# A change to a kernel

A Trainium2 kernel in raw Bass. Each change is traced through the code before it is run; then its result is given, and at the end why.

## The kernel

This version passes the check below. Parts that the changes do not touch are left out, as marked.

~~~python
import concourse.bass as bass
from concourse import mybir
from contextlib import ExitStack
def attention_moe_layer(nc, tokens, wq, wk, wv, wo, w_gates, rms_w, Wg, W1, b1, W11, b11, W2, b2,
                        Ws1, bs1, Ws11, bs11, Ws2, bs2, out):
    f32, f32r, bf16 = mybir.dt.float32, mybir.dt.float32r, mybir.dt.bfloat16
    i32, u32 = mybir.dt.int32, mybir.dt.uint32
    ALU, ACT, X = mybir.AluOpType, mybir.ActivationFunctionType, mybir.AxisListType.X
    P = 128
    N, D = tokens.shape[1], tokens.shape[2]
    HEADS, DH = wq.shape[0], wq.shape[2]
    E, H = W1.shape[0], W1.shape[2]
    HS = Ws1.shape[1]
    NT = N // P
    PAIRS = HEADS // 2
    BANK = 512
    BT = BANK // P
    NC = N // BANK
    TOPK = 2
# ... lines 20 to 22 left out
    SLOT_TILES = TOPK * N // P + E
    REGION = N // P
    SORTED = (E + 1) * N
    HALF = NT // 2
    XB = 6
    WB = 3
    YB = 4
    IDS = 8
    UPB = UP + UP // P
    WALL = UPB + HB * D
    GT8 = P // E
    RMS_EPS = 2.0 ** -23
    LN_EPS = 1e-5
# ... lines 36 to 38 left out
    chunks = [[(c, min(BANK, (t + 1) * P - c * BANK)) for c in range(t // BT + 1)] for t in ORDER]
    GROUPS = 2 * sum(len(c) for c in chunks)
    PROJECTIONS = 3 * NC
    FILLS = GROUPS + PROJECTIONS
    KQ_FILLS = PROJECTIONS - NC
    FREED = FILLS - NC
    RING = 4
# ... lines 46 to 51 left out
        return first[s, h] + len(chunks[s])
    last_use = [max(s for s in range(NT) if ORDER[s] // BT >= c) for c in range(NC)]
    project_at = {NT: [(K, 3), (K, 2), (K, 1), (K, 0)], NT + 1: [(Q, 3), (Q, 2), (Q, 1), (Q, 0), (V, 3)],
                  NT + 2: [(V, 2), (V, 1), (V, 0)]}
# ... lines 56 to 61 stand in the diff
        n = len(chunks[s])
        cut = n // 2 if n > 2 else 0
        return [(a, b) for a, b in ((0, cut), (cut, n)) if b > a]
    PLACE = {"scores": -0.15, "turn": 1.0, "times_v": 0.77, "times_wo": 0.6, "project": 0.0}
    ACT_LAG = {"scores": 0.1, "turn": -0.3, "times_v": -0.15, "project": -0.3}
    DVE_LAG = {"turn": -0.2, "times_v": -0.4, "times_wo": 0.2}
    def pair_units(last, lag):
        placed = []
        for s in range(NT + 3):
# ... lines 71 to 81 left out
            for k, units in enumerate(stages):
                for i, x in enumerate(units):
# ... lines 84 to 92 left out
    def ahead(units, after, x):
        at = units.index(after) + 1
        return units[:at] + [x] + units[at:]
    START = [("project", w, 0, c, 0) for c in range(NC) for w in (K, Q)] + [("project", V, 0, c, 0) for c in range(NC)]
# ... lines 97 to 113 left out
    long_rows = {x: n for n, x in enumerate((s, h) for s in range(NT) if len(chunks[s]) > 1 for h in range(2))}
    ROWS = len(long_rows)
    def numbered(units, stages):
        return {x: n for n, x in enumerate(x for x in units if x[0] in stages)}
# ... lines 118 to 120 left out
    high_of = {x: n for n, x in enumerate(x for x in PE_UNITS[0] if x[0] == "project" and x[1] != V)}
    start_high_of = {x: n for n, x in enumerate(x for x in START if x[1] != V)}
# ... lines 123 to 127 left out
    with ctx:
        def sb(name, shape, dt, stack=ctx):
            return stack.enter_context(nc.sbuf_tensor(name, shape, dt))
        def sem(name):
            return ctx.enter_context(nc.semaphore(name))
        x_acc = sb("x_acc", [P, NT, D], f32)
        ws_up = sb("ws_up", [P, 2, HS], f32)
        ws_down = sb("ws_down", [P, SB, D], f32)
        wq_sb = sb("wq_sb", [P, HEADS, DH], f32)
        wk_sb = sb("wk_sb", [P, HEADS, DH], f32)
        wv_sb = sb("wv_sb", [P, HEADS * DH], f32)
        wo_sb = sb("wo_sb", [P, PAIRS, D], f32)
        wgate_sb = sb("wgate_sb", [P, HEADS], f32)
# ... lines 141 to 147 stand in the diff
        b2_pad = sb("b2_pad", [P, GT8, D], f32)
        bs_col = sb("bs_col", [P, 2, SB], f32)
        bs2_pad = sb("bs2_pad", [P, GT8, D], f32)
        ie = sb("ie", [P, NT, E], f32)
        it = sb("it", [1, SLOT_TILES, E], f32)
        region = sb("region", [P, E], f32)
        it1 = sb("it1", [1, SLOT_TILES], f32)
        counts = [sb(f"counts{k}", [P, E, HALF + 1], f32) for k in range(2)]
        ones_row = sb("ones_row", [P, E], f32)
        carry = sb("carry", [P, E, HALF + 1], f32)
# ... lines 158 to 161 left out
        mv = sb("mv", [P, NT, 2], f32)
        rstd = sb("rstd", [P, 2, NT], f32)
        shift = sb("shift", [P, NT], f32)
        attn = ExitStack()
        tT = sb("tT", [P, N], f32, attn)
        wkq_p = sb("wkq_p", [P, 2, P], f32, attn)
        q_hl = [sb(f"q_hl{h}", [P, N], f32r, attn) for h in range(2)]
        k_h = [sb(f"k_h{h}", [P, N], f32r, attn) for h in range(2)]
        k_l = [sb(f"k_l{h}", [P, N], f32r, attn) for h in range(2)]
        v_sb = sb("v_sb", [P, NT, P], f32, attn)
        probs = [[sb(f"probs{b}{h}", [P, N], f32, attn) for h in range(2)] for b in range(2)]
        xn = probs[0][0][:, :].rearrange("p (n d) -> p n d", d=D)
        probsT = [[sb(f"probsT{b}{h}", [P, NT, P], f32, attn) for h in range(2)] for b in range(2)]
        wo_p = sb("wo_p", [P, D], f32, attn)
        outT = [[sb(f"outT{b}{h}", [P, P], f32, attn) for h in range(2)] for b in range(2)]
        gate1 = sb("gate1", [P, NT, HEADS], f32, attn)
        cmin = sb("cmin", [P, 2, NC], f32, attn)
        nmax = sb("nmax", [P, 2 * NT], f32, attn)
        rsum = sb("rsum", [P, 2 * NT], f32, attn)
# ... lines 181 to 192 stand in the diff
        idx8 = sb("idx8", [P, NT, 8], u32, moe)
        idxf = sb("idxf", [P, TOPK, NT], f32, moe)
        hot = sb("hot", [P, TOPK, NT, E], f32, moe)
        routed = sb("routed", [P, NT * E], bf16, moe)
        rank = sb("rank", [P, NT, E], f32, moe)
        before = [sb(f"before{k}", [P, E, HALF + 1], f32, moe) for k in range(2)]
        cnt_i = sb("cnt_i", [P, E], i32, moe)
        tiles_n = sb("tiles_n", [P, E], f32, moe)
        tiles_end = sb("tiles_end", [P, E], f32, moe)
        picked = sb("picked", [P, TOPK, NT, E], f32, moe)
        slot_f = sb("slot_f", [P, TOPK, NT], f32, moe)
        slot = sb("slot", [P, TOPK, NT], u32, moe)
        past = sb("past", [1, SLOT_TILES, E], f32, moe)
        gaps = sb("gaps", [P, E], f32, moe)
        row_f = sb("row_f", [1, SLOT_TILES], f32, moe)
        row_i = sb("row_i", [1, SLOT_TILES], i32, moe)
        exp_f = sb("exp_f", [1, SLOT_TILES], f32, moe)
        exp_i = sb("exp_i", [1, SLOT_TILES], i32, moe)
        gated = sb("gated", [P, 2, NT, E], f32, moe)
        gat = sb("gat", [P, 4, NT], f32, moe)
# ... lines 213 to 227 stand in the diff
        ps_s = [bank(f"ps_s{i}") for i in range(RING)]
        ps_t = [bank(f"ps_t{i}") for i in range(2)]
        ps_o = [bank(f"ps_o{i}") for i in range(2)]
        def up_bank(n, a):
            return ((ps_s[1], ps_s[2]), (ps_s[3], ps_o[1]))[n % 2][a]
        def logit_bank(c):
            return ps_s[0] if c in (n0, n1) else ps_o[0]
        def count_bank(i):
            return (ps_s[0], ps_o[0])[i]
        def x_bank(i):
            return (ps_s[3], ps_s[2], ps_t[1], ps_t[0])[i]
        x_in = [sem(f"x_in{c}") for c in range(NC)]
        start_w, w_in, wo_in, gw_in = sem("start_w"), sem("w_in"), sem("wo_in"), sem("gw_in")
        moe_in, shw_in, b2_set, b2_in = sem("moe_in"), sem("shw_in"), sem("b2_set"), sem("b2_in")
        gated_ready, gT_psum, gT_ready = sem("gated_ready"), sem("gT_psum"), sem("gT_ready")
        out_done = sem("out_done")
        zero_set, zfill, consts, ident_set = sem("zero_set"), sem("zfill"), sem("consts"), sem("ident_set")
        pool_step = sem("pool_step")
        dve_step, act_step = sem("dve_step"), sem("act_step")
        bcol_in = sem("bcol_in")
        ms_ready, std_ready, rms_ready, xn_ready, xnT_ready, tT_ready = (sem(n) for n in (
            "ms_ready", "std_ready", "rms_ready", "xn_ready", "xnT_ready", "tT_ready"))
        z_ready, ez_ready, gate_ready = sem("z_ready"), sem("ez_ready"), sem("gate_ready")
        pair_w, pair_wo, k_twice, v_ready = (sem(n) for n in ("pair_w", "pair_wo", "k_twice", "v_ready"))
        fill, freed, high = sem("fill"), sem("freed"), sem("high")
        row_max, exp_done = sem("row_max"), sem("exp_done")
        turned, moved0, moved1 = sem("turned"), sem("moved0"), sem("moved1")
        pv_done, out_ready, wo_done, acc_done = sem("pv_done"), sem("out_ready"), sem("wo_done"), sem("acc_done")
        loop_step, gated_sum = sem("loop_step"), sem("gated_sum")
        var_ready, ln_rstd, x1_ready = sem("var_ready"), sem("ln_rstd"), sem("x1_ready")
        x1T_psum, x1T_ready = sem("x1T_psum"), sem("x1T_ready")
        lg_psum, gate_diff, gate_tanh = sem("lg_psum"), sem("gate_diff"), sem("gate_tanh")
        routed_ready, count_psum, slots_ready, expert_ready = (sem(n) for n in (
            "routed_ready", "count_psum", "slots_ready", "expert_ready"))
        table_ready = sem("table_ready")
        scattered, rows_ready = sem("scattered"), sem("rows_ready")
# ... lines 264 to 270 stand in the diff
        w_ready = sem("w_ready")
        y_out = [sem(f"y_out{b}") for b in range(YB)]
# ... lines 273 to 279 stand in the diff
        block = ctx.enter_context(nc.Block())
        @block.sync
        def _(sp):
            for s in (wo_done, pv_done, turned, freed, moved0, moved1, out_ready, acc_done):
                sp.sem_inc(s, ONE)
            for c in range(NC):
                sp.dma_start(x_acc[:, c * BT:(c + 1) * BT, :],
                             tokens[0, c * BANK:(c + 1) * BANK, :].rearrange("(n p) d -> p n d", p=P)).then_inc(x_in[c], 16)
# ... lines 288 to 298 left out
            def k_across(unit, highs, frees):
                c = unit[3]
                cols = slice(c * BANK, (c + 1) * BANK)
                for k_part, part_ready, count in ((k_h, high, highs + 1), (k_l, freed, frees + 1)):
                    sp.wait_ge(part_ready, count)
                    for h in range(2):
                        rows, other = slice(h * DH, (h + 1) * DH), slice((1 - h) * DH, (2 - h) * DH)
                        sp.dma_start(k_part[h][other, cols].bitcast(f32),
                                     k_part[h][rows, cols].bitcast(f32)).then_inc(k_twice, 16)
# ... lines 308 to 311 left out
            for k in range(GT8):
                sp.dma_start(b2_pad[k * E:(k + 1) * E, k, :], b2).then_inc(b2_in, 16)
                sp.dma_start(bs2_pad[k * E:(k + 1) * E, k, :],
                             bs2.rearrange("(a d) -> a d", a=1).to_broadcast([E, D])).then_inc(b2_in, 16)
# ... lines 316 to 319 left out
            sp.dma_start(ws_up[:, 1, :], Ws11).then_inc(shw_in, 16)
            sp.dma_start(ws_down[:, :, :], Ws2.rearrange("(m p) d -> p m d", p=P)).then_inc(shw_in, 16)
            sp.wait_ge(zero_set, 2)
            view = x_sorted.rearrange("(g n p) d -> g p n d", p=P, n=BT)
# ... lines 324 to 330 stand in the diff
                    if x[:2] == ("project", K):
                        k_across(x, p * KQ_FILLS + (KQ_FILLS + high_of[x]),
                                 p * FREED + (KQ_FILLS + fill_of[x] + ONE))
                if p == 0:
                    empty_groups(range(groups // 2, groups))
# ... lines 336 to 342 stand in the diff
            sp.dma_start(w_all[:, :, H:UP], W11.rearrange("e d h -> d e h")).then_inc(moe_in, 16)
            for m in range(HB):
                sp.dma_start(w_all[:, :, UPB + m * D:UPB + (m + 1) * D],
                             W2[:, m * P:(m + 1) * P, :].rearrange("e p d -> p e d")).then_inc(moe_in, 16)
            with nc.allow_non_contiguous_dma("a column of biases of each block of hidden values, 16 KB"):
                for a, b in enumerate((b1, b11)):
# ... lines 349 to 353 left out
            def load_rows(r):
                sp.load(regs[r % 2], row_i[0:1, r * IDS:(r + 1) * IDS])
                first_rows[r % 2][:] = [sp.snap(reg, min_val=0, max_val=SORTED - P) for reg in regs[r % 2]]
            sp.wait_ge(table_ready, 1)
            load_rows(0)
            sp.wait_ge(scattered, 16 * TOPK * NT)
            for n in range(SLOT_TILES):
                if n % IDS == 1 and n // IDS + 1 < SLOT_TILES // IDS:
                    load_rows(n // IDS + 1)
                if n >= XB:
                    sp.wait_ge(xgT_psum, n - XB + 1)
                    sp.wait_ge(row_noted, n - XB + 1)
                at = first_rows[n // IDS % 2][n % IDS]
# ... lines 367 to 382 stand in the diff
            nc.gpsimd.memset(mask[:, :], 0.0).then_inc(pool_step, 1)
            nc.gpsimd.memset(tri_b[:, :], 1.0).then_inc(pool_step, 1)
            nc.gpsimd.memset(ones_b[:, :], 1.0).then_inc(consts, 1)
            nc.gpsimd.memset(b2_pad[:, :, :], 0.0).then_inc(b2_set, 1)
            nc.gpsimd.memset(bs2_pad[:, :, :], 0.0).then_inc(b2_set, 1)
            nc.gpsimd.memset(zeros[:, :], 0.0).then_inc(zero_set, 1)
# ... lines 389 to 391 left out
            nc.gpsimd.iota(empty_row[:, :], pattern=[[P, SORTED // P]], base=TOPK * N,
                           channel_multiplier=1).then_inc(zero_set, 1)
            pool.wait_ge(pool_step, 3)
            nc.gpsimd.affine_select(out=ident[:, :], in_=ident[:, :], compare_op=ALU.not_equal, fill=1.0,
                                    base=0, pattern=[[-1, P]], channel_multiplier=1).then_inc(ident_set, 1)
            nc.gpsimd.affine_select(out=mask[:, BANK - P:BANK], in_=mask[:, BANK - P:BANK], compare_op=ALU.is_ge,
                                    fill=MASKED, base=0, pattern=[[-1, P]], channel_multiplier=1).then_inc(consts, 1)
            nc.gpsimd.affine_select(out=tri_b[:, :], in_=tri_b[:, :], compare_op=ALU.is_gt, fill=0.0,
                                    base=0, pattern=[[1, P]], channel_multiplier=-1).then_inc(consts, 1)
            pool.wait_ge(w_in, 48)
            pool.wait_ge(wo_in, 16)
            def project_weights(p):
                for n, w in enumerate((wk_sb, wq_sb)):
                    nc.gpsimd.tensor_copy(wkq_p[:, n, :].rearrange("d (a e) -> d a e", a=2),
                                          w[:, bass.ds(p * 2, 2), :]).then_inc(pair_w, 1)
            def out_weights(p):
                nc.gpsimd.tensor_copy(wo_p[:, :], wo_sb[:, bass.ds(p, 1), :]
                                      .rearrange("d a e -> d (a e)")).then_inc(pair_wo, 1)
            out_weights(0)
            nc.gpsimd.iota(ie[:, :, :], pattern=[[0, NT], [1, E]], base=0, channel_multiplier=0,
                           allow_small_or_imprecise_dtypes=True).then_inc(route_consts, 1)
            nc.gpsimd.iota(it[:, :, :], pattern=[[1, SLOT_TILES], [0, E]], base=0, channel_multiplier=0,
                           allow_small_or_imprecise_dtypes=True).then_inc(route_consts, 1)
            nc.gpsimd.iota(it1[:, :], pattern=[[1, SLOT_TILES]], base=0, channel_multiplier=0,
                           allow_small_or_imprecise_dtypes=True).then_inc(route_consts, 1)
            nc.gpsimd.iota(region[:, :], pattern=[[REGION, E]], base=0, channel_multiplier=0,
                           allow_small_or_imprecise_dtypes=True).then_inc(route_consts, 1)
            nc.gpsimd.iota(counts[0][:, :, 0], pattern=[[N, E]], base=0, channel_multiplier=0,
# ... lines 420 to 425 left out
            def row_scale(i):
                cols = slice(NORM_ORDER[i] * BT, (NORM_ORDER[i] + 1) * BT)
                pool.wait_ge(var_ready, i + 1)
                nc.gpsimd.tensor_tensor(rstd[:, 0, cols], rstd[:, 1, cols], halves[:, cols], ALU.pow).then_inc(ln_rstd, 1)
            def gated_sums(p):
                for s in range(NT):
# ... lines 432 to 436 left out
                    nc.gpsimd.tensor_tensor(rden[:, s % 4, :], rsum[:, 2 * s:2 * s + 2],
                                            gate1[:, ORDER[s], bass.ds(p * 2, 2)], ALU.mult).then_inc(gated_sum, 1)
            for p in range(PAIRS - 1):
# ... lines 440 to 444 left out
                if p == 0:
                    pool.wait_ge(b2_in, 16 * 2 * GT8)
                    nc.gpsimd.tensor_tensor(b2_pad[:, :, :], b2_pad[:, :, :], bs2_pad[:, :, :], ALU.add).then_inc(b2_summed, 1)
            gated_sums(PAIRS - 1)
            row_scale(1)
# ... lines 450 to 461 stand in the diff
                        nc.gpsimd.indirect_dma_start(
                            out=x_sorted, out_offset=bass.IndirectOffsetOnAxis(ap=slot[:, k, t:t + 1], axis=0),
                            in_=rows[k][:, t, :], in_offset=None).then_inc(scattered, 16)
                    if i == 0 and t == tiles[0]:
# ... lines 466 to 472 stand in the diff
                if n + 4 < SLOT_TILES:
                    note_row(n + 4)
# ... lines 475 to 482 stand in the diff
                _, w, _, c, _ = unit
                act.wait_ge(fill, fills + 1)
                if w == V:
                    if p is not None:
                        act.wait_ge(pv_done, p * NT + (ONE + last_use[c] + 1))
                    nc.scalar.activation(v_sb[:, c * BT:(c + 1) * BT, :].rearrange("p n e -> p (n e)"),
                                         ps_s[n % RING][:, :], ACT.Copy).then_inc(v_ready, 1)
                else:
                    for h in range(2):
                        rows = slice(h * DH, (h + 1) * DH)
                        ins = nc.scalar.activation((k_h, q_hl)[w][h][rows, c * BANK:(c + 1) * BANK],
                                                   ps_s[n % RING][rows, :], ACT.Copy)
                    ins.then_inc(high, 1)
            for i in range(NC + 2):
                if i < NC:
                    cols = slice(i * BT, (i + 1) * BT)
                    act.wait_ge(ms_ready, i + 1)
                    nc.scalar.activation(stat[:, 1, cols], stat[:, 0, cols], ACT.Sqrt).then_inc(std_ready, 1)
                    act.wait_ge(rms_ready, i + 1)
                    for t in range(i * BT, (i + 1) * BT):
                        ins = nc.scalar.activation(xn[:, t, :], x_acc[:, t, :], ACT.Copy, scale=stat[:, 2, t:t + 1])
                    ins.then_inc(xn_ready, 1)
# ... lines 505 to 508 left out
            nc.scalar.activation(gate1[:, :, :].rearrange("p n h -> p (n h)"), ps_o[0][:, 0:NT * HEADS], ACT.Exp,
                                 scale=-1.0).then_inc(ez_ready, 1)
            for c in range(NC):
                project(*started("project", V, 0, c, 0), None)
            def x_across(c):
                i = NORM_ORDER.index(c)
                act.wait_ge(x1T_psum, i + 1)
                nc.scalar.activation(xT[:, c * BANK:(c + 1) * BANK], x_bank(i)[:, :], ACT.Copy).then_inc(x1T_ready, 1)
            def rows_twice(c):
                cols = slice(c * BT, (c + 1) * BT)
                act.wait_ge(x1_ready, BT * (NORM_ORDER.index(c) + 1))
                nc.scalar.activation(rows[1][:, cols, 0:D], rows[0][:, cols, 0:D], ACT.Copy).then_inc(rows_ready, 1)
            def pair(p, units, fill_of):
                def exps(s, h, n):
                    w = (ORDER[s] + 1) * P
                    row = slice(2 * s + h, 2 * s + h + 1)
# ... lines 525 to 531 left out
                def move(s, h, c, w):
                    g = first[s, h] + c
                    if g % 2 == 0:
# ... lines 535 to 537 left out
                        nc.scalar.activation(
                            probsT[s % 2][h][:, c * BT:c * BT + w // P, :].rearrange("p n i -> p (n i)"),
                            ps_t[0][:, 0:w], ACT.Copy).then_inc(moved0, 1)
                def unload(s):
                    act.wait_ge(pv_done, p * NT + (ONE + s + 1))
                    act.wait_ge(wo_done, p * NT + (ONE + max(s - 1, 0)))
                    for h in range(2):
                        rows = slice(h * DH, (h + 1) * DH)
                        nc.scalar.activation(outT[s % 2][h][rows, :], ps_o[s % 2][rows, 0:P], ACT.Copy).then_inc(out_ready, 1)
# ... lines 547 to 564 left out
            def gate_difference(i):
                tiles = slice(SETS[i][0], SETS[i][-1] + 1)
                act.wait_ge(gate_diff, i + 1)
                nc.scalar.activation(gat[:, 1, tiles], gat[:, 0, tiles], ACT.Tanh, scale=0.5).then_inc(gate_tanh, 1)
            def gates_across(i):
                k = SETS[i][0] // GT8
                act.wait_ge(gT_psum, i + 1)
                nc.scalar.activation(gatedT[:, k, :], ps_s[0][:, k * P:(k + 1) * P], ACT.Copy).then_inc(gT_ready, 1)
            act.wait_ge(shw_in, 16 * 5)
            act.wait_ge(acc_done, ONE + PAIRS * NT)
            for n in range(NC * SB):
# ... lines 576 to 594 left out
                    gates_across(1)
            def x_turned(n):
                act.wait_ge(xgT_psum, n + 1)
                nc.scalar.activation(xgT[:, n % 2, :], ps_t[n % 2][:, 0:P], ACT.Copy).then_inc(xgT_ready, 1)
# ... lines 599 to 606 stand in the diff
                b = n % 2
                act.wait_ge(w_ready, n + 1)
                act.wait_ge(up_e, n * 2 + 1)
                for m in range(HB):
                    cols = slice(m * P, (m + 1) * P)
                    nc.scalar.activation(sil[:, b, cols], ps_s[2 * b][:, cols], ACT.Silu,
                                         bias=w_now[:, n % WB, UP + m:UP + m + 1]).then_inc(sil_e, 1)
                if n + 2 < SLOT_TILES:
                    x_turned(n + 2)
                if n >= 1:
# ... lines 617 to 636 stand in the diff
        @block.vector
        def _(dve):
            steps = [0]
            def link(ins):
                steps[0] += 1
                ins.then_inc(dve_step, 1)
                dve.wait_ge(dve_step, steps[0])
            def project(unit, n, highs):
                _, w, _, c, _ = unit
                if w != V:
                    dve.wait_ge(high, highs + 1)
                    cols = slice(c * BANK, (c + 1) * BANK)
                    for h in range(2):
                        rows = slice(h * DH, (h + 1) * DH)
                        free = slice((1 - h) * DH, (2 - h) * DH)
                        low = (k_l[h][rows, cols], q_hl[h][free, cols])[w]
                        ins = nc.vector.tensor_tensor(low, ps_s[n % RING][rows, :],
                                                      (k_h, q_hl)[w][h][rows, cols].bitcast(f32), ALU.subtract)
                    ins.then_inc(freed, 1)
            for i in range(NC + 2):
                if i < NC:
                    cols = slice(i * BT, (i + 1) * BT)
                    dve.wait_ge(x_in[i], 16)
                    for t in range(i * BT, (i + 1) * BT):
                        ins = nc.vector.tensor_tensor_reduce(out=xn[:, t, :], in0=x_acc[:, t, :], in1=x_acc[:, t, :],
                                                             scale=1.0 / D, scalar=RMS_EPS, op0=ALU.mult, op1=ALU.add,
                                                             accum_out=stat[:, 0, t:t + 1])
                    ins.then_inc(ms_ready, 1)
                    dve.wait_ge(std_ready, i + 1)
                    nc.vector.reciprocal(stat[:, 2, cols], stat[:, 1, cols]).then_inc(rms_ready, 1)
                if i == 0:
                    dve.wait_ge(gw_in, 48)
                if 1 <= i <= NC:
                    c = i - 1
                    dve.wait_ge(xnT_ready, c + 1)
                    nc.vector.tensor_scalar(tT[:, c * BANK:(c + 1) * BANK], ps_t[c % 2][:, :], rmsw[:, 0:1], None,
                                            ALU.mult).then_inc(tT_ready, 1)
# ... lines 674 to 678 left out
            nc.vector.tensor_scalar(gate1[:, :, :], gate1[:, :, :], 1.0, None, ALU.add).then_inc(gate_ready, 1)
            dve.wait_ge(gate_ready, 1)
            dve.wait_ge(consts, 7)
            def statistics(src, tiles):
                for t in tiles:
                    ins = nc.vector.bn_stats(bn[:, t, :], src(t))
                link(ins)
                for t in tiles:
                    ins = nc.vector.bn_aggr(mv[:, t, :], bn[:, t, :])
                link(ins)
            def norm(stage, c):
                i, tiles, cols = NORM_ORDER.index(c), range(c * BT, (c + 1) * BT), slice(c * BT, (c + 1) * BT)
                if stage == "stats":
                    dve.wait_ge(acc_done, (PAIRS - 1) * NT + ONE + summed[c])
                    statistics(lambda t: x_acc[:, t, :], tiles)
                    nc.vector.tensor_scalar(rstd[:, 1, cols], mv[:, cols, 1], LN_EPS, None, ALU.add).then_inc(var_ready, 1)
                else:
                    dve.wait_ge(ln_rstd, i + 1)
                    for t in tiles:
                        nc.vector.tensor_scalar(rows[0][:, t, 0:D], x_acc[:, t, :], mv[:, t, 0:1], rstd[:, 0, t:t + 1],
                                                ALU.subtract, ALU.mult).then_inc(x1_ready, 1)
            def in_set(i):
                return slice(SETS[i][0], SETS[i][-1] + 1)
            def largest_logits(i):
                cols = in_set(i)
                dve.wait_ge(lg_psum, 2 * (i + 1))
                link(nc.vector.tensor_copy(logits[:, cols, :].rearrange("p n e -> p (n e)"),
                                           logit_bank((n0, n2)[i])[:, cols.start * E:cols.stop * E]))
# ... lines 707 to 712 stand in the diff
            def choose(i):
                cols = in_set(i)
                for k in range(TOPK):
                    ins = nc.vector.tensor_copy(idxf[:, k, cols], idx8[:, cols, k])
                link(ins)
                link(nc.vector.tensor_tensor(hot[:, :, cols, :],
                                             ie[:, cols, :].unsqueeze(1).to_broadcast([P, TOPK, HALF, E]),
# ... lines 720 to 727 stand in the diff
                if i == 1:
                    link(nc.vector.tensor_copy(counts[1][:, :, 0], before[0][:, :, HALF]))
                dve.wait_ge(count_psum, i + 1)
                link(nc.vector.tensor_copy(counts[i][:, :, 1:], bank[:, 3 * P:4 * P].rearrange("p (n e) -> p e n", e=E)))
                link(nc.vector.tensor_tensor_scan(before[i][:, :, :].rearrange("p e n -> p (e n)"),
                                                  carry[:, :, :].rearrange("p e n -> p (e n)"),
                                                  counts[i][:, :, :].rearrange("p e n -> p (e n)"), 0.0, ALU.mult, ALU.add))
                link(nc.vector.tensor_tensor(rank[:, cols, :], bank[:, 2 * P:3 * P].rearrange("p (n e) -> p n e", e=E),
                                             before[i][:, :, 0:HALF].rearrange("p e n -> p n e"), ALU.add))
# ... lines 737 to 751 stand in the diff
            LINKS = 2 * NT
            def pair(p, units, fill_of):
                count = [0]
                def link_in(ins):
                    count[0] += 1
                    ins.then_inc(loop_step, 1)
                    dve.wait_ge(loop_step, p * LINKS + count[0])
                def scores(s, h, c, w, n):
# ... lines 760 to 762 left out
                    row = slice(2 * s + h, 2 * s + h + 1)
                    least = cmin[:, h, c:c + 1] if (s, h) in long_rows else nmax[:, row]
                    if c == len(chunks[s]) - 1:
                        nc.vector.tensor_tensor_reduce(
                            out=probs[s % 2][h][:, c * BANK:c * BANK + w], in0=ps_s[n % RING][:, 0:w],
                            in1=mask[:, BANK - w:BANK], scale=-SCALE, scalar=-MASKED, op0=ALU.add, op1=ALU.min,
                            accum_out=least).then_inc(freed, 1)
                    else:
                        nc.vector.tensor_scalar(
                            probs[s % 2][h][:, c * BANK:c * BANK + w], ps_s[n % RING][:, 0:w], -SCALE, None,
                            ALU.mult, ALU.min, accum_out=least).then_inc(freed, 1)
# ... lines 774 to 776 left out
                def move(s, h, c, w):
                    g = first[s, h] + c
                    if g % 2 == 1:
# ... lines 780 to 782 left out
                        nc.vector.tensor_copy(
                            probsT[s % 2][h][:, c * BT:c * BT + w // P, :].rearrange("p n i -> p (n i)"),
                            ps_t[1][:, 0:w]).then_inc(moved1, 1)
                def row_factor(s):
                    dve.wait_ge(gated_sum, p * NT + (s + 1))
                    link_in(nc.vector.reciprocal(rden[:, s % 4, :], rden[:, s % 4, :]))
                def add(s):
                    t = ORDER[s]
                    dve.wait_ge(wo_done, p * NT + (ONE + s + 1))
                    link_in(nc.vector.scalar_tensor_tensor(
                        out=x_acc[:, t, :], in0=ps_o[s % 2][:, P:P + D], scalar=rden[:, s % 4, 0:1], in1=x_acc[:, t, :],
                        op0=ALU.mult, op1=ALU.add))
                    nc.vector.scalar_tensor_tensor(
                        out=x_acc[:, t, :], in0=ps_o[s % 2][:, P + D:P + 2 * D], scalar=rden[:, s % 4, 1:2], in1=x_acc[:, t, :],
                        op0=ALU.mult, op1=ALU.add).then_inc(acc_done, 1)
# ... lines 798 to 818 left out
            def shared_act(n):
# ... lines 820 to 823 left out
                nc.vector.scalar_tensor_tensor(out=act_s[:, n // SB % 2, m, :], in0=up_bank(n, 1)[:, :],
                                               scalar=bs_col[:, 1, m:m + 1], in1=sil_s[:, n % 2, :],
                                               op0=ALU.add, op1=ALU.mult).then_inc(act_done, 1)
            def shared_add(i):
# ... lines 828 to 830 left out
                nc.vector.tensor_tensor(shared[:, cols, :], ps_t[i % 2][:, :].rearrange("p (n d) -> p n d", d=D),
                                        rows[0][:, cols, 0:D], ALU.add).then_inc(shared_done, 1)
# ... lines 833 to 883 left out
            shared_add(NC - 2)
            shared_add(NC - 1)
# ... lines 886 to 892 left out
            def weights_of(n):
# ... lines 894 to 896 left out
                nc.vector.tensor_copy(w_now[:, n % WB, :], w_all[:, bass.ds(e, 1), :]
# ... lines 898 to 901 left out
            for n in range(SLOT_TILES):
                b = n % 2
                if n + 1 < SLOT_TILES:
# ... lines 905 to 908 left out
                for m in range(HB):
                    dve.wait_ge(sil_e, n * HB + (m + 1))
                    cols = slice(m * P, (m + 1) * P)
                    ins = nc.vector.scalar_tensor_tensor(
                        out=hid[:, b, cols], in0=ps_s[2 * b + 1][:, cols],
                        scalar=w_now[:, n % WB, UP + HB + m:UP + HB + m + 1], in1=sil[:, b, cols],
                        op0=ALU.add, op1=ALU.mult)
# ... lines 916 to 940 stand in the diff
                return nc.tensor.transpose(dst, src, ident[:, :])
            def project(unit, n, q):
                _, w, _, c, _ = unit
                if w == V:
                    for j in range(BT):
                        t = c * BT + j
                        mm = nc.tensor.matmul(ps_s[n % RING][:, j * P:(j + 1) * P], tT[:, t * P:(t + 1) * P],
                                              wv_sb[:, bass.ds(q * P, P)], start=True, stop=True)
                else:
                    mm = nc.tensor.matmul(ps_s[n % RING][:, :], wkq_p[:, w, :],
                                          tT[:, c * BANK:(c + 1) * BANK], start=True, stop=True)
# ... lines 952 to 959 left out
            for i in range(NC + 1):
                if i < NC:
# ... lines 962 to 964 left out
                    for j in range(BT):
                        mm = turn(ps_t[i % 2][:, j * P:(j + 1) * P], xn[:, i * BT + j, :])
                    mm.then_inc(xnT_ready, 1)
                if i >= 1:
# ... lines 969 to 974 left out
                    for t in range((i - 1) * BT, i * BT):
                        mm = nc.tensor.matmul(ps_o[0][:, t * HEADS:(t + 1) * HEADS], tT[:, t * P:(t + 1) * P],
# ... lines 977 to 979 left out
            for c in range(NC):
# ... lines 981 to 983 left out
            def norm(stage, c):
                i = NORM_ORDER.index(c)
                if stage == "turn_x":
                    pe.wait_ge(x1_ready, BT * (i + 1))
# ... lines 988 to 996 left out
            def pair(p, units, fill_of):
                def free_bank(n):
                    if n < RING:
                        pe.wait_ge(v_ready, p * NC + (n + 1))
                    else:
                        pe.wait_ge(freed, p * FREED + (ONE + KQ_FILLS + n - RING + 1))
                def scores(s, h, c, w, n):
                    t = ORDER[s]
                    if s == 0 and h == 0:
                        pe.wait_ge(freed, p * FREED + (ONE + KQ_FILLS))
                        pe.wait_ge(k_twice, p * (64 * NC) + 64 * NC)
# ... lines 1008 to 1013 left out
                def turn_probs(s, h, c, w):
# ... lines 1015 to 1018 left out
                    for j in range(w // P):
                        at = c * BANK + j * P
                        mm = turn(ps_t[g % 2][:, j * P:(j + 1) * P], probs[s % 2][h][:, at:at + P])
                    mm.then_inc(turned, 1)
                def times_v(s, c, end):
                    t = ORDER[s]
                    if c == 0:
                        if s == 0:
                            pe.wait_ge(v_ready, p * NC + NC)
# ... lines 1028 to 1031 left out
                    for j in range(c * BT, min(end * BT, t + 1)):
                        for h in range(2):
                            rows = slice(h * DH, (h + 1) * DH)
# ... lines 1035 to 1092 left out
            def places(i):
                tiles = SETS[i]
# ... lines 1095 to 1099 left out
            def gates_across(i):
                k = SETS[i][0] // GT8
                pe.wait_ge(gated_ready, i + 1)
# ... lines 1103 to 1128 left out
            pe.wait_ge(shared_done, NC)
            def turn_in(n):
                pe.wait_ge(xg_in[n % XB], 16 * (n // XB + 1))
                turn(ps_t[n % 2][:, 0:P], xg[:, n % XB, 0:D]).then_inc(xgT_psum, 1)
            def expert_down(n):
                pe.wait_ge(hid_e, n + 1)
                if n >= 2:
                    pe.wait_ge(y_ready, n - 1)
                for m in range(HB):
                    at = UPB + m * D
# ... lines 1139 to 1177 left out
~~~

## The check

Each version is built for the chip and then run in the instruction-level simulator with its race detector on. The run must end, and the outputs must be finite and agree with the reference within bounds. A version can fail by a data race, a semaphore race, a deadlock, NaN or inf, wrong values, a read of memory that it has not written, or a refusal by the build. The simulator fills memory that was never written with NaN and refuses most reads of bytes that still belong to an earlier tile.

## Change 1, to the kernel above

~~~diff
--- before.py
+++ after.py
@@ -56,6 +56,8 @@
     NORM_ORDER = sorted(range(NC), key=lambda c: max(s for s in range(NT) if ORDER[s] // BT == c))
     summed = [max(s for s in range(NT) if ORDER[s] // BT == c) + 1 for c in range(NC)]
     n0, n1, n2, n3 = NORM_ORDER
+    PIECES = ((0, 2), (2, 6), (6, 10), (10, 14), (14, 16))
+    LAST = len(PIECES) - 1
     SETS = (range(n1 * BT, (n0 + 1) * BT), range(n3 * BT, (n2 + 1) * BT))
     assert [len(t) for t in SETS] == [HALF, HALF]
     def pv_groups(s):
@@ -141,7 +143,7 @@
         wr_sb = sb("wr_sb", [P, E], f32)
         rmsw = sb("rmsw", [P, 1], f32)
         ident = sb("ident", [P, P], f32)
-        zeros = sb("zeros", [P, BANK], f32)
+        zeros = sb("zeros", [P, BT * (D + 1)], f32)
         empty_row = sb("empty_row", [P, SORTED // P], i32)
         mask = sb("mask", [P, BANK], f32)
         stat = sb("stat", [P, 4, NT], f32)
@@ -181,12 +183,12 @@
         rden = sb("rden", [P, 4, 2], f32, attn)
         attn.close()
         moe = ExitStack()
-        rows0 = sb("rows0", [P, NT, D + 1], f32, moe)
+        rows0 = sb("rows0", [P, NT, D + 2], f32, moe)
         w_all = sb("w_all", [P, E, WALL], f32, moe)
         shared = sb("shared", [P, NT, D], f32, moe)
         gatedT = sb("gatedT", [P, NT // GT8, P], f32, moe)
         xT = sb("xT", [P, N], f32, moe)
-        rows1 = sb("rows1", [P, NT, D + 1], f32, moe)
+        rows1 = sb("rows1", [P, NT, D + 2], f32, moe)
         rows = (rows0, rows1)
         logits = sb("logits", [P, NT, E], f32, moe)
         top8 = sb("top8", [P, NT, 8], f32, moe)
@@ -213,15 +215,15 @@
         sil_s = sb("sil_s", [P, 2, BANK], f32, moe)
         act_s = sb("act_s", [P, 2, SB, BANK], f32, moe)
         w_now = sb("w_now", [P, WB, WALL], f32, moe)
-        xg = sb("xg", [P, XB, D + 1], f32, moe)
-        row_all = sb("row_all", [P, SLOT_TILES], u32, moe)
+        xg = sb("xg", [P, XB, D + 2], f32, moe)
+        row_all = sb("row_all", [P, SLOT_TILES, 2], u32, moe)
         xgT = sb("xgT", [P, 2, P], f32, moe)
         sil = sb("sil", [P, 2, H], f32, moe)
         hid = sb("hid", [P, 2, H], f32, moe)
         y_sb = sb("y_sb", [P, YB, D], f32, moe)
-        yg = act_s[:, :, :, :].rearrange("p k m (j d) -> p k (m j) d", d=D)
+        yg = act_s[:, :, :, :].rearrange("p i m (j d) -> p (i m j) d", d=D).rearrange("p (t k) d -> p t k d", k=TOPK)
         moe.close()
-        x_sorted = nc.dram_tensor("x_sorted", (SORTED, D + 1), f32, kind="Internal").ap()
+        x_sorted = nc.dram_tensor("x_sorted", (SORTED, D + 2), f32, kind="Internal").ap()
         y_rows = nc.dram_tensor("y_rows", (TOPK * N + SORTED, D), f32, kind="Internal").ap()
         def bank(name):
             return ctx.enter_context(nc.psum_tensor(name, [P, BANK], f32))
@@ -264,7 +266,7 @@
         halves_set = sem("halves_set")
         route_consts, b2_summed = sem("route_consts"), sem("b2_summed")
         row_noted = sem("row_noted")
-        yg_in = [sem(f"yg_in{c}") for c in range(NC)]
+        yg_in = [sem(f"yg_in{i}") for i in range(len(PIECES))]
         up_s, sil_done, act_done, down_s, shared_done = (sem(n) for n in (
             "up_s", "sil_done", "act_done", "down_s", "shared_done"))
         xg_in = [sem(f"xg_in{b}") for b in range(XB)]
@@ -273,7 +275,7 @@
         xgT_psum, xgT_ready, up_e, sil_e, hid_e = (sem(n) for n in (
             "xgT_psum", "xgT_ready", "up_e", "sil_e", "hid_e"))
         down_e, y_ready = sem("down_e"), sem("y_ready")
-        y_scaled = sem("y_scaled")
+        y_pair, gates_ready, fin_last = sem("y_pair"), sem("gates_ready"), sem("fin_last")
         fin_var, fin_std, fin_shift, fin_ready = sem("fin_var"), sem("fin_std"), sem("fin_shift"), sem("fin_ready")
         ONE = 1
         groups = SORTED // (BT * P)
@@ -324,7 +326,7 @@
             numbers = x_sorted.rearrange("(r n p) d -> r p n d", p=P, n=REGION)
             def empty_groups(groups):
                 for g in groups:
-                    sp.dma_start(view[g, :, :, 0:D], zeros[:, :].rearrange("p (n d) -> p n d", d=D)).then_inc(zfill, 16)
+                    sp.dma_start(view[g, :, :, 0:D + 1], zeros[:, :].rearrange("p (n d) -> p n d", d=D + 1)).then_inc(zfill, 16)
             empty_groups(range(groups // 2))
             for p in range(PAIRS - 1):
                 for x in PE_UNITS[0]:
@@ -336,7 +338,7 @@
                 if p == 1:
                     with nc.allow_non_contiguous_dma("one number of each row, 136 KB"):
                         for r in range(E + 1):
-                            sp.dma_start(numbers[r, :, :, D].bitcast(i32),
+                            sp.dma_start(numbers[r, :, :, D + 1].bitcast(i32),
                                          empty_row[:, r * REGION:(r + 1) * REGION]).then_inc(zfill, 16)
             sp.wait_ge(freed, ONE + KQ_FILLS + (PAIRS - 1) * FREED + GROUPS)
             sp.dma_start(w_all[:, :, 0:H], W1.rearrange("e d h -> d e h")).then_inc(moe_in, 16)
@@ -367,16 +369,16 @@
                 sp.dma_start(xg[:, n % XB, :], x_sorted[bass.ds(at, P), :]).then_inc(xg_in[n % XB], 16)
             for b in range(YB):
                 sp.wait_ge(y_out[b], 16 * (SLOT_TILES // YB))
-            for c in range(NC):
-                for k in range(TOPK):
-                    at = k * N + c * BANK
-                    sp.dma_start(yg[:, k, c * BT:(c + 1) * BT, :],
-                                 y_rows[at:at + BANK, :].rearrange("(n p) d -> p n d", p=P)).then_inc(yg_in[c], 16)
-            for c in range(NC):
-                sp.wait_ge(fin_ready, c + 1)
-                sp.dma_start(out[0, c * BANK:(c + 1) * BANK, :].rearrange("(n p) d -> p n d", p=P),
-                             x_acc[:, c * BT:(c + 1) * BT, :]).then_inc(out_done, 16)
-            sp.wait_ge(out_done, 16 * NC)
+            pairs = y_rows[0:TOPK * N, :].rearrange("(n p k) d -> p n (k d)", p=P, k=TOPK)
+            results = out[0].rearrange("(n p) d -> p n d", p=P)
+            for i, (a, b) in enumerate(PIECES):
+                sp.dma_start(yg[:, a:b, :, :].rearrange("p n k d -> p n (k d)"), pairs[:, a:b, :]).then_inc(yg_in[i], 16)
+            for i, (a, b) in enumerate(PIECES):
+                sp.wait_ge(fin_ready, i + 1)
+                if i == LAST:
+                    sp.wait_ge(fin_last, 1)
+                sp.dma_start(results[:, a:b, :], x_acc[:, a:b, :]).then_inc(out_done, 16)
+            sp.wait_ge(out_done, 16 * len(PIECES))
         @block.gpsimd
         def _(pool):
             nc.gpsimd.memset(ident[:, :], 0.0).then_inc(pool_step, 1)
@@ -450,12 +452,13 @@
             row_scale(2)
             pool.wait_ge(acc_done, ONE + PAIRS * NT)
             for k in range(TOPK):
-                nc.gpsimd.iota(rows[k][:, :, D].bitcast(i32), pattern=[[P, NT]], base=k * N,
-                               channel_multiplier=1).then_inc(pool_step, 1)
+                nc.gpsimd.iota(rows[k][:, :, D + 1].bitcast(i32), pattern=[[TOPK * P, NT]], base=k,
+                               channel_multiplier=TOPK).then_inc(pool_step, 1)
             pool.wait_ge(pool_step, 5)
             pool.wait_ge(zfill, 16 * (groups + E + 1))
             for i, tiles in enumerate(SETS):
                 pool.wait_ge(rows_ready, 2 * (i + 1))
+                pool.wait_ge(gates_ready, TOPK * (i + 1))
                 pool.wait_ge(slots_ready, i + 1)
                 for t in tiles:
                     for k in range(TOPK):
@@ -466,7 +469,7 @@
                         row_scale(3)
             def note_row(n):
                 pool.wait_ge(xg_in[n % XB], 16 * (n // XB + 1))
-                nc.gpsimd.tensor_copy(row_all[:, n:n + 1], xg[:, n % XB, D:D + 1].bitcast(u32)).then_inc(row_noted, 1)
+                nc.gpsimd.tensor_copy(row_all[:, n, :], xg[:, n % XB, D:D + 2].bitcast(u32)).then_inc(row_noted, 1)
             for n in range(4):
                 note_row(n)
             for n in range(SLOT_TILES):
@@ -475,8 +478,12 @@
                 pool.wait_ge(row_noted, n + 1)
                 pool.wait_ge(y_ready, n + 1)
                 nc.gpsimd.indirect_dma_start(
-                    out=y_rows, out_offset=bass.IndirectOffsetOnAxis(ap=row_all[:, n:n + 1], axis=0),
+                    out=y_rows, out_offset=bass.IndirectOffsetOnAxis(ap=row_all[:, n, 1:2], axis=0),
                     in_=y_sb[:, n % YB, :], in_offset=None).then_inc(y_out[n % YB], 16)
+            for i, (a, b) in enumerate(PIECES):
+                if i > 0:
+                    pool.wait_ge(yg_in[i], 16)
+                    nc.gpsimd.tensor_tensor(yg[:, a:b, 0, :], yg[:, a:b, 0, :], yg[:, a:b, 1, :], ALU.add).then_inc(y_pair, 1)
         @block.scalar
         def _(act):
             def project(unit, n, fills, p):
@@ -599,8 +606,10 @@
             def y_out_of_psum(n):
                 if n >= YB:
                     act.wait_ge(y_out[n % YB], 16 * (n // YB))
+                act.wait_ge(row_noted, n + 1)
                 act.wait_ge(down_e, n + 1)
-                nc.scalar.activation(y_sb[:, n % YB, :], ps_o[n % 2][:, 0:D], ACT.Copy).then_inc(y_ready, 1)
+                nc.scalar.activation(y_sb[:, n % YB, :], ps_o[n % 2][:, 0:D], ACT.Copy,
+                                     scale=row_all[:, n, 0:1].bitcast(f32)).then_inc(y_ready, 1)
             x_turned(0)
             x_turned(1)
             for n in range(SLOT_TILES):
@@ -617,20 +626,17 @@
                     y_out_of_psum(n - 1)
             y_out_of_psum(SLOT_TILES - 1)
             act.preload_act_table(ACT.Sqrt)
-            act.wait_ge(gated_ready, 1)
-            for i in range(NC + 2):
-                if i < NC:
-                    act.wait_ge(yg_in[i], 16 * TOPK)
-                    for t in range(i * BT, (i + 1) * BT):
-                        ins = nc.scalar.activation(yg[:, 0, t, :], yg[:, 0, t, :], ACT.Copy, scale=gat[:, 2, t:t + 1])
-                    ins.then_inc(y_scaled, 1)
-                if 1 <= i <= NC:
-                    cols = slice((i - 1) * BT, i * BT)
-                    act.wait_ge(fin_var, i)
-                    nc.scalar.activation(rstd[:, 0, cols], rstd[:, 1, cols], ACT.Sqrt).then_inc(fin_std, 1)
-                if i >= 2:
-                    act.wait_ge(fin_shift, i - 1)
-                    for t in range((i - 2) * BT, (i - 1) * BT):
+            for i in range(len(PIECES) + 1):
+                if i <= LAST:
+                    a, b = PIECES[i]
+                    act.wait_ge(fin_var, i + 1)
+                    nc.scalar.activation(rstd[:, 0, a:b], rstd[:, 1, a:b], ACT.Sqrt).then_inc(fin_std, 1)
+                if i >= 1:
+                    a, b = PIECES[i - 1]
+                    act.wait_ge(fin_shift, i)
+                    if i - 1 == LAST:
+                        b = a + (b - a) // 2
+                    for t in range(a, b):
                         ins = nc.scalar.activation(x_acc[:, t, :], shared[:, t, :], ACT.Identity,
                                                    bias=shift[:, t:t + 1], scale=rstd[:, 1, t:t + 1])
                     ins.then_inc(fin_ready, 1)
@@ -707,6 +713,8 @@
                 for t in SETS[i]:
                     ins = nc.vector.max(top8[:, t, :], logits[:, t, :])
                 link(ins)
+                nc.vector.tensor_tensor(gat[:, 0, cols], top8[:, cols, 1], top8[:, cols, 0],
+                                        ALU.subtract).then_inc(gate_diff, 1)
                 for t in SETS[i]:
                     ins = nc.vector.max_index(idx8[:, t, :], top8[:, t, :], logits[:, t, :])
                 link(ins)
@@ -720,8 +728,6 @@
                                              idxf[:, :, cols].unsqueeze(3).to_broadcast([P, TOPK, HALF, E]), ALU.is_equal))
                 nc.vector.tensor_tensor(routed[:, cols.start * E:cols.stop * E].rearrange("p (n e) -> p n e", e=E),
                                         hot[:, 0, cols], hot[:, 1, cols], ALU.add).then_inc(routed_ready, 1)
-                nc.vector.tensor_tensor(gat[:, 0, cols], top8[:, cols, 1], top8[:, cols, 0],
-                                        ALU.subtract).then_inc(gate_diff, 1)
             def place(i):
                 cols = in_set(i)
                 bank = count_bank(i)
@@ -737,15 +743,17 @@
                 link(nc.vector.tensor_tensor(picked[:, :, cols, :], hot[:, :, cols, :],
                                              rank[:, cols, :].unsqueeze(1).to_broadcast([P, TOPK, HALF, E]), ALU.mult))
                 link(nc.vector.tensor_reduce(slot_f[:, :, cols], picked[:, :, cols, :], X, ALU.add))
+                dve.wait_ge(gate_tanh, i + 1)
+                for k in range(TOPK):
+                    nc.vector.tensor_scalar(rows[k][:, cols, D], gat[:, 1, cols], (-0.5, 0.5)[k], 0.5,
+                                            ALU.mult, ALU.add).then_inc(gates_ready, 1)
                 nc.vector.tensor_copy(slot[:, :, cols], slot_f[:, :, cols]).then_inc(slots_ready, 1)
             def gates(i):
                 cols = in_set(i)
-                dve.wait_ge(gate_tanh, i + 1)
-                nc.vector.tensor_scalar(gat[:, 2, cols], gat[:, 1, cols], -0.5, 0.5, ALU.mult, ALU.add)
-                link(nc.vector.tensor_scalar(gat[:, 3, cols], gat[:, 1, cols], 0.5, 0.5, ALU.mult, ALU.add))
+                dve.wait_ge(gates_ready, TOPK * (i + 1))
                 for k in range(TOPK):
                     ins = nc.vector.tensor_tensor(gated[:, k, cols], hot[:, k, cols],
-                                                  gat[:, 2 + k, cols].unsqueeze(2).to_broadcast([P, HALF, E]), ALU.mult)
+                                                  rows[k][:, cols, D].unsqueeze(2).to_broadcast([P, HALF, E]), ALU.mult)
                 link(ins)
                 nc.vector.tensor_tensor(gated[:, 0, cols], gated[:, 0, cols], gated[:, 1, cols],
                                         ALU.add).then_inc(gated_ready, 1)
@@ -916,25 +924,31 @@
                 ins.then_inc(hid_e, 1)
                 if n % IDS == IDS // 2 and n // IDS + 1 < SLOT_TILES // IDS:
                     load_experts(n // IDS + 1)
-            for i in range(NC + 1):
-                if i < NC:
-                    dve.wait_ge(yg_in[i], 16 * TOPK)
-                    tiles, cols = range(i * BT, (i + 1) * BT), slice(i * BT, (i + 1) * BT)
-                    for t in tiles:
-                        ins = nc.vector.scalar_tensor_tensor(out=shared[:, t, :], in0=yg[:, 1, t, :],
-                                                             scalar=gat[:, 3, t:t + 1], in1=shared[:, t, :],
-                                                             op0=ALU.mult, op1=ALU.add)
-                    link(ins)
-                    dve.wait_ge(y_scaled, i + 1)
-                    link(nc.vector.tensor_tensor(shared[:, cols, :], yg[:, 0, cols, :], shared[:, cols, :], ALU.add))
-                    statistics(lambda t: shared[:, t, :], tiles)
-                    nc.vector.tensor_scalar(rstd[:, 1, cols], mv[:, cols, 1], LN_EPS, None, ALU.add).then_inc(fin_var, 1)
+            def add_first(i):
+                a, b = PIECES[i]
+                if i == 0:
+                    dve.wait_ge(yg_in[0], 16)
+                    link(nc.vector.tensor_tensor(yg[:, a:b, 0, :], yg[:, a:b, 0, :], yg[:, a:b, 1, :], ALU.add))
+                else:
+                    dve.wait_ge(y_pair, i)
+                link(nc.vector.tensor_tensor(shared[:, a:b, :], yg[:, a:b, 0, :], shared[:, a:b, :], ALU.add))
+            for i in range(len(PIECES) + 1):
+                if i <= LAST:
+                    a, b = PIECES[i]
+                    add_first(i)
+                    statistics(lambda t: shared[:, t, :], range(a, b))
+                    nc.vector.tensor_scalar(rstd[:, 1, a:b], mv[:, a:b, 1], LN_EPS, None, ALU.add).then_inc(fin_var, 1)
                 if i >= 1:
-                    cols = slice((i - 1) * BT, i * BT)
+                    a, b = PIECES[i - 1]
                     dve.wait_ge(fin_std, i)
-                    link(nc.vector.reciprocal(rstd[:, 1, cols], rstd[:, 0, cols]))
-                    nc.vector.scalar_tensor_tensor(out=shift[:, cols], in0=mv[:, cols, 0], scalar=-1.0,
-                                                   in1=rstd[:, 1, cols], op0=ALU.mult, op1=ALU.mult).then_inc(fin_shift, 1)
+                    link(nc.vector.reciprocal(rstd[:, 1, a:b], rstd[:, 0, a:b]))
+                    nc.vector.scalar_tensor_tensor(out=shift[:, a:b], in0=mv[:, a:b, 0], scalar=-1.0,
+                                                   in1=rstd[:, 1, a:b], op0=ALU.mult, op1=ALU.mult).then_inc(fin_shift, 1)
+                if i - 1 == LAST:
+                    for t in range(a + (b - a) // 2, b):
+                        ins = nc.vector.tensor_scalar(x_acc[:, t, :], shared[:, t, :], mv[:, t, 0:1], rstd[:, 1, t:t + 1],
+                                                      ALU.subtract, ALU.mult)
+                    ins.then_inc(fin_last, 1)
         @block.tensor
         def _(pe):
             def turn(dst, src):
~~~

### Trace

1. Hunks in order.
 - PIECES (five token-tile ranges over 16 tiles) and LAST are added.
 - `zeros` grows to BT*(D+1) columns; `rows0`, `rows1`, `xg` and `x_sorted` grow to D+2 columns; `row_all` becomes [P, SLOT_TILES, 2].
 - `yg` becomes a (tile, k, d) view of `act_s`; `yg_in` gets five semaphores; `y_scaled` goes; `y_pair`, `gates_ready`, `fin_last` come.
 - SP: the zero fill covers columns 0..D, the empty ids go to column D+1, and the final loads and stores go by piece.
 - Pool: ids in column D+1 are 2*token+k; there is a new wait on `gates_ready`, a two-column `note_row`, and pair adds.
 - ACT: `y_out_of_psum` waits `row_noted` and scales by the gate; the tail goes by piece.
 - DVE: `gate_diff` moves earlier, gates are written into `rows[k][:, :, D]` in `place`, and the tail goes by piece.

2. Sizes. `zeros` used to be viewed as "(n d)" with d=D over 512 columns, so D=128 and BT=4. PIECES ends at 16, so NT=16, N=2048, NC=4, HALF=8. The count bank holds "(n e)" in 128 columns, so E=16 and SLOT_TILES = 32+16 = 48. The new `zeros` is 516 columns = 4×129, which matches `view[g, :, :, 0:D + 1]`.

3. Is every byte of `x_sorted` written before `xg` is loaded? Columns 0..128 come from the zero fill and column 129 from `empty_row`. The scatter of `rows[k][:, t, :]` then overwrites all 130 columns of the used rows. The fill count stays groups+E+1 DMAs, which is what Pool waits for before the scatter. An empty row has gate 0 and an id from TOPK*N up, so a zero result goes to the spare area. Closed.

4. Id layout. `base=k`, step 256 per tile and 2 per partition give id = 2*(128t+p)+k: tile 0, p 0, k 1 is 1; tile 15, p 127, k 1 is 4095. `pairs` reads "(n p k) d", row 256n+2p+k, which is the same. `yg` has 2·4·4 = 32 blocks of 128, split as (t k) = 16×2, so the pair of one tile is 256 contiguous floats. The DMA shapes agree: [128, b-a, 256].

5. Who writes the gate column before the scatter reads it? In `place(i)`: `dve.wait_ge(gate_tanh, i + 1)`, then two `tensor_scalar` writes, each incrementing `gates_ready`. Pool waits 2 for set 0 and 4 for set 1. k=0 gets 0.5-0.5·tanh, k=1 gets 0.5+0.5·tanh, of half (second minus first logit); that is the two-way softmax. `rows_twice` writes only 0:D and the iota only D+1, so the bytes are disjoint. `gates(i)` reads the column after its own wait on `gates_ready`. All increments come from DVE in order, so no wait can be met by a stranger.

6. Can the new wait in `place` close a cycle? It needs ACT's `gate_difference(i)`, which waits `gate_diff` i+1, now issued in `largest_logits` right after the linked `max`, so before `choose` and `place` on DVE. Any cycle would need ACT to stand, ahead of `gate_difference(i)`, directly or through another engine, on a DVE increment issued behind that new wait. The call sites are in the left-out lines 576-594 and 833-883. On the printed lines the increment was moved ahead and nothing is circular; this stays a residual risk.

7. Overlay of `rows` on attention buffers. `rows0` is 16·130·4 = 8320 bytes, over `tT` (8192) and 128 bytes of `wkq_p` (8192..9216); it was 8256 before, also into `wkq_p` only. `w_all` therefore moves by 64 bytes. Does its early load now reach live `v_sb`? `v_sb` starts at 9216+6·8192 = 58368. HB and H are not printed; if H is 256, `w_all` is 16·772·4 = 49408 and ends at 57728, short of it. `rows1` still falls on `probs`. `place` comes after the PE's logits and counts, and DVE writes `hot` there already in `choose`. Nothing printed breaks.

8. Raw gate bits through `tensor_copy(row_all[:, n, :], ... bitcast(u32))` on Pool. Could the values be damaged? The Trainium skill gives Pool's ordinary elementwise path as computing in fp32. If a u32 copy went through fp32, 0x3F000000-sized patterns (about 2^30) would round to multiples of 64, changing a gate by at most 2^-18 or so of itself. The result stays finite, and 1.0 cannot become more than 0x3F800000. Ids are below 2^24 and exact. So the loss is far below a plausible bound.

9. ACT scale. `y_out_of_psum(n)` waits `row_noted` n+1. Pool notes 0..3 first, then at trip n notes n+4 before waiting `y_ready` n+1. For n=4: noted in trip 0 ahead of the `y_ready` 1 wait. For n=47: noted in trip 43. `note_row(n+4)` needs the load of tile n+4, which SP issues after `xgT_psum` n-1 and `row_noted` n-1, both earlier. No cycle. A [P,1] f32 pointer scale with Copy is already used for `xn`, and the bitcast gives the right dtype.

10. Tail semaphores. SP loads five pieces after all `y_out` reach 16·12, one DMA per `yg_in`, so 16 means landed. DVE adds piece 0 itself; Pool adds 1..4 and `y_pair` reaches i for piece i, matching `dve.wait_ge(y_pair, i)`. Trip 0: `fin_var` 1. Trip 1: `fin_var` 2, wait `fin_std` 1, `fin_shift` 1. ACT trip 1: `fin_var` 2, `fin_std` 2, `fin_shift` 1, `fin_ready` 1. Trip 5: DVE waits `fin_std` 5, gives `fin_shift` 5; ACT writes tile 14 and `fin_ready` 5; DVE writes tile 15 and `fin_last`. SP waits both for the last piece. `out_done` reaches 80 = 16·5.

11. Same-engine hazards in the tail. The piece-0 add, the `shared` add, the statistics and the reciprocal are all linked, so DVE's last `tensor_scalar` reads settled `mv` and `rstd`. `rstd[:, 1]` is overwritten only after `fin_std`. The removed ACT wait on `gated_ready` guarded `gat[:, 2]`, which no line reads any more. Pool's in-place adds are on tiles 2..15, disjoint from DVE's 0..1.

12. Operand legality: all new Pool operands are in SBUF, and the two pointer scalars of the last `tensor_scalar` are both f32. SBUF growth is some 500 bytes.

13. Weighing: no printed line gives a fault. The riskiest new access is the scatter's read of the gate column, closed by `pool.wait_ge(gates_ready, TOPK * (i + 1))`. What remains is the unseen site of `gate_difference` and rounding of the gate bits. The forecast is a pass.

Verdict before the run: it passes the check (chance of passing: 80 in 100).

### Result

The version passed the check. It also gave the right result on a Trainium2 chip.

## Why change 1 passed

A near version failed with a data race:

~~~text
RaceCondition: Single-core race (core 0)
READ(x_acc) without proper synchronization with prior op WRITE(x_acc) which is Activation instruction #757, but this READ is only synchronized with Activation instructions through #756. The current op is SDMA packets on HWDGE queue of SP (qSPDynamicHW) engines 0,1,2,3,4,5,6,7,8,9,10,11,12,13,14,15 (#274 on engine 0).
Prior Instruction I-3201 : ACT Activation wait:S[fin_shift]>=5 out=[dt.float32@x_acc_set+1792:[[2048, 128], [1, 128]]] in=[dt.float32@shared_set+1792:[[2048, 128], [1, 128]], dt.float32@shift_set+14:[[16, 128], [1, 1]], dt.float32@rstd_set+30:[[32, 128], [1, 1]], 0] func=ActivationFunctionType.Identity  update:S[fin_ready]++1
[cut]
~~~

From that version to this one:

~~~diff
--- before.py
+++ after.py
@@ -375,7 +375,6 @@
                 sp.dma_start(yg[:, a:b, :, :].rearrange("p n k d -> p n (k d)"), pairs[:, a:b, :]).then_inc(yg_in[i], 16)
             for i, (a, b) in enumerate(PIECES):
-                if i < LAST:
-                    sp.wait_ge(fin_ready, i + 1)
-                else:
+                sp.wait_ge(fin_ready, i + 1)
+                if i == LAST:
                     sp.wait_ge(fin_last, 1)
                 sp.dma_start(results[:, a:b, :], x_acc[:, a:b, :]).then_inc(out_done, 16)
@@ -950,5 +949,4 @@
                         ins = nc.vector.tensor_scalar(x_acc[:, t, :], shared[:, t, :], mv[:, t, 0:1], rstd[:, 1, t:t + 1],
                                                       ALU.subtract, ALU.mult)
-                    dve.wait_ge(fin_ready, LAST + 1)
                     ins.then_inc(fin_last, 1)
         @block.tensor
~~~

The place easiest to break is the last store. `PIECES` ends with `(14, 16)`, and ACT halves it: `b = a + (b - a) // 2` leaves it tile 14. DVE writes tile 15 and raises `fin_last`. One SP DMA reads both tiles, so it needs both writers. The passing SP loop runs `sp.wait_ge(fin_ready, i + 1)` for every piece, 5 for the last, and then `sp.wait_ge(fin_last, 1)`.

The near version made SP skip `fin_ready` for the last piece and put `dve.wait_ge(fin_ready, LAST + 1)` on DVE ahead of `ins.then_inc(fin_last, 1)`. But `ins` is the `tensor_scalar` already issued before that wait. The increment belongs to that instruction and fires when it completes, a rule of the Trainium skill's PSUM page. The wait holds only what DVE issues after it, so `fin_last` says nothing about ACT's write of tile 14.

The message names the pair: the SP DMA's read of `x_acc`, and ACT's write at `x_acc_set+1792` = 14·128, tile 14, I-3201, which raises `fin_ready`. "Only synchronized with Activation instructions through #756" fits SP's last wait on `fin_ready` there, for 4; that #756 is tile 13 is likely, since the message does not say so. The near version on a chip: not run.

The trace in hindsight. Step 10 decided it: ACT writes tile 14, DVE tile 15, and "SP waits both for the last piece", with `fin_ready` 5 and `fin_last` 1. That is the pair the near version lost, though step 13 ranked the gate column as the riskiest access.

Step 12 is false: "some 500 bytes". The printed growth is 16 for `zeros`, 64 each for `rows0` and `rows1`, 24 for `xg` and 192 for `row_all`, 360 bytes in all.

Step 6 rested on left-out call sites and step 7 on a guessed H of 256. The pass settles that no deadlock or race arose there in the simulator. It and the chip run also settle step 8's doubt: any rounding of the gate bits stayed within bounds.

To carry over. When a tile range stored by one DMA is split between two engines, check that the engine issuing the DMA waits for both writers. A wait placed after an instruction is issued does not delay the increment attached to that instruction with `then_inc`.
